# Pairwise-interaction running sum moved into a PSUM bank, with the Vector engine's per-step order in the layer-1 loop rearranged

A Trainium2 kernel in raw Bass, reviewed for correctness before it was run.

## The reference

~~~python
import numpy as np
import jax
import jax.numpy as jnp
def _softmax(x, axis=-1):
    return jax.nn.softmax(x, axis=axis)
def _gelu(x):
    return jax.nn.gelu(x, approximate=True)
def _silu(x):
    return jax.nn.silu(x)
def _sigmoid(x):
    return jax.nn.sigmoid(x)
def _layernorm(x, axis=-1, eps=1e-05):
    m = jnp.mean(x, axis=axis, keepdims=True)
    v = jnp.var(x, axis=axis, keepdims=True)
    return (x - m) / jnp.sqrt(v + eps)
def _scatter_add(tgt, idx, src, axis=0):
    return tgt.at[idx].add(src)
def _segment_sum(src, seg, n):
    return jax.ops.segment_sum(src, seg, n)
kernel_name = 'mk_rec_standalone_d1_rec_r8_8d88cc'
def setup_inputs(seed: int=0):
    np.random.seed(seed)
    _w = jnp.asarray
    def _rec_inputs():
        import jax
        import jax.numpy as jnp
        _rk = jax.random.key(seed)
        r_x = -0.000125008 + 0.999885 * jax.random.normal(jax.random.fold_in(_rk, 1), (2048, 32, 64), jnp.float32)
        return r_x
    r_x = _rec_inputs()
    def _L0_rec_setup():
        import jax, jax.numpy as jnp
        import numpy as np
        B, N_FEAT, D = (2048, 32, 64)
        HID1, HID2, HOF = (1024, 512, 64)
        OUT = 1
        N_PAIRS = N_FEAT * (N_FEAT - 1) // 2
        EPS = 1e-05
        def _batchnorm(h, g, beta):
            m = jnp.mean(h, axis=0)
            v = jnp.var(h, axis=0)
            return g * (h - m) * jax.lax.rsqrt(v + EPS) + beta
        _IU, _JU = np.triu_indices(N_FEAT, k=1)
        key = jax.random.key(seed)
        ks = jax.random.split(key, 16)
        s = 0.02
        return {'x': jax.random.normal(ks[0], (B, N_FEAT, D), dtype=jnp.float32), 'W1': jax.random.normal(ks[1], (N_FEAT * D, HID1), dtype=jnp.float32) * s, 'b1': jnp.zeros((HID1,), jnp.float32), 'g1': jnp.ones((HID1,), jnp.float32), 'beta1': jnp.zeros((HID1,), jnp.float32), 'W2': jax.random.normal(ks[2], (HID1, HID2), dtype=jnp.float32) * s, 'b2': jnp.zeros((HID2,), jnp.float32), 'g2': jnp.ones((HID2,), jnp.float32), 'beta2': jnp.zeros((HID2,), jnp.float32), 'W3': jax.random.normal(ks[3], (HID2, HOF), dtype=jnp.float32) * s, 'b3': jnp.zeros((HOF,), jnp.float32), 'Wc': jax.random.normal(ks[4], (HOF + N_PAIRS, OUT), dtype=jnp.float32) * s, 'bc': jnp.zeros((OUT,), jnp.float32)}
    _L0_rec_all = _L0_rec_setup()
    _L0_rec_in = {k: v for k, v in _L0_rec_all.items() if k in ('W1', 'b1', 'g1', 'beta1', 'W2', 'b2', 'g2', 'beta2', 'W3', 'b3', 'Wc', 'bc')}
    del _L0_rec_all
    return {'r_x': r_x, 'L0_rec_W1': _L0_rec_in['W1'], 'L0_rec_b1': _L0_rec_in['b1'], 'L0_rec_g1': _L0_rec_in['g1'], 'L0_rec_beta1': _L0_rec_in['beta1'], 'L0_rec_W2': _L0_rec_in['W2'], 'L0_rec_b2': _L0_rec_in['b2'], 'L0_rec_g2': _L0_rec_in['g2'], 'L0_rec_beta2': _L0_rec_in['beta2'], 'L0_rec_W3': _L0_rec_in['W3'], 'L0_rec_b3': _L0_rec_in['b3'], 'L0_rec_Wc': _L0_rec_in['Wc'], 'L0_rec_bc': _L0_rec_in['bc']}
def reference(r_x, L0_rec_W1, L0_rec_b1, L0_rec_g1, L0_rec_beta1, L0_rec_W2, L0_rec_b2, L0_rec_g2, L0_rec_beta2, L0_rec_W3, L0_rec_b3, L0_rec_Wc, L0_rec_bc):
    import jax
    import jax.numpy as jnp
    def _L0_rec_ref(x, W1, b1, g1, beta1, W2, b2, g2, beta2, W3, b3, Wc, bc):
        import jax, jax.numpy as jnp
        import numpy as np
        B, N_FEAT, D = (2048, 32, 64)
        HID1, HID2, HOF = (1024, 512, 64)
        OUT = 1
        N_PAIRS = N_FEAT * (N_FEAT - 1) // 2
        EPS = 1e-05
        def _batchnorm(h, g, beta):
            m = jnp.mean(h, axis=0)
            v = jnp.var(h, axis=0)
            return g * (h - m) * jax.lax.rsqrt(v + EPS) + beta
        _IU, _JU = np.triu_indices(N_FEAT, k=1)
        gram = jnp.einsum('bnd,bmd->bnm', x, x)
        pairs = gram[:, _IU, _JU]
        flat = x.reshape(x.shape[0], -1)
        h = _batchnorm(jax.nn.relu(flat @ W1 + b1), g1, beta1)
        h = _batchnorm(jax.nn.relu(h @ W2 + b2), g2, beta2)
        hof = h @ W3 + b3
        inter = jnp.concatenate([hof, pairs], axis=1)
        return inter @ Wc + bc
    y = _L0_rec_ref(r_x, L0_rec_W1, L0_rec_b1, L0_rec_g1, L0_rec_beta1, L0_rec_W2, L0_rec_b2, L0_rec_g2, L0_rec_beta2, L0_rec_W3, L0_rec_b3, L0_rec_Wc, L0_rec_bc)
    return y
_drawn_inputs = setup_inputs
def setup_inputs(seed=0):
    import zlib
    import numpy as np
    out = dict(_drawn_inputs(seed))
    spreads = {'L0_rec_b1': (0.0, 2.0),
     'L0_rec_g1': (1.0, 0.6),
     'L0_rec_beta1': (0.0, 2.0),
     'L0_rec_b2': (0.0, 2.0),
     'L0_rec_g2': (1.0, 0.6),
     'L0_rec_beta2': (0.0, 0.8),
     'L0_rec_b3': (0.0, 2.0)}
    factors = {'L0_rec_W1': 2.777, 'L0_rec_W2': 2.77, 'L0_rec_W3': 2.716}
    for name, (base, spread) in spreads.items():
        noise = np.random.default_rng([zlib.crc32(name.encode()), seed]).standard_normal(out[name].shape)
        drawn = base * np.exp(spread * noise) if base else spread * noise
        out[name] = jnp.asarray(drawn.astype(out[name].dtype))
    for name, factor in factors.items():
        out[name] = (out[name] * factor).astype(out[name].dtype)
    return out
~~~

## The kernel before

This version passed the check below.

~~~python
import concourse.bass as bass
from concourse import mybir
from contextlib import ExitStack
FP32 = mybir.dt.float32
FP32R = mybir.dt.float32r
ALU = mybir.AluOpType
ACT = mybir.ActivationFunctionType
AX = mybir.AxisListType
P = 128
B, NF, D = 2048, 32, 64
F = NF * D
H1, H2, HO = 1024, 512, 64
EPS = 1e-5
NT = 512
TILES = B // NT
KT = F // P
DK = P // NF
HALF = H1 // 2
MT = HALF // P
K2 = H1 // P
M2 = H2 // P
XT_SLOTS = 8
HL_SLOTS = 4
W_STAGE = 4
PROD = 2
BLKS = NT // 32
HB = NT // 2
HALVES = (slice(0, BLKS // 2), slice(BLKS // 2, BLKS))
V_B = TILES + 1
V_END = V_B + TILES
LAG = HL_SLOTS
C_AT = KT - 6
WARM_UP = 22
HALF1_AT = 3 * KT // 4
TURNED_EARLY = KT // 2
def build(nc, x, W1, b1, g1, beta1, W2, b2, g2, beta2, W3, b3, Wc, bc, out):
    ctx = ExitStack()
    with ctx:
        def sb(name, shape, dt=FP32):
            return ctx.enter_context(nc.sbuf_tensor(name, shape, dt))
        def sem(name):
            return ctx.enter_context(nc.semaphore(name))
        w_hl = sb("w_hl", [P, KT, 2, HALF], FP32R)
        x_hl = sb("x_hl", [P, HL_SLOTS, 2, NT], FP32R)
        xT = sb("xT", [P, XT_SLOTS, NT])
        x_raw = sb("x_raw", [P, BLKS, NT])
        h1 = sb("h1", [P, K2, TILES, NT])
        sum_in = sb("sum_in", [P, TILES, NT])
        pair_prod = sb("pair_prod", [P, PROD, NT])
        h2 = x_raw[:, :, :].rearrange("p (m n) c -> p m n c", m=M2)
        c1w2 = x_raw[:, 0, :]
        w2_raw = x_raw[:, 1:1 + K2, :]
        setup = h1[:, K2 - 2, :, :]
        ident = setup[:, 0, 0:P]
        c_full = setup[:, 0, P:2 * P].rearrange("p (j e) -> p j e", e=DK)
        ones = sb("ones", [P, P])
        c_raw = sb("c_raw", [P, NF])
        c_mask = sb("c_mask", [P, DK])
        c_hl = sb("c_hl", [P, 2, P], FP32R)
        NPAR = 3 * K2 + 3 * M2
        par_rows = setup[0:NPAR, 1, 0:P]
        par = sb("par", [P, NPAR])
        b1_c, g1_c, be1_c = (par[:, i * K2:(i + 1) * K2] for i in range(3))
        b2_c, g2_c, be2_c = (par[:, 3 * K2 + i * M2:3 * K2 + (i + 1) * M2] for i in range(3))
        w3 = xT[:, 0, 0:M2 * HO].rearrange("p (m h) -> p m h", m=M2)
        w3p = xT[:, 1, 0:M2 * HO].rearrange("p (m h) -> p m h", m=M2)
        wc_b, b3_b, b3p = (xT[:, 2, i * HO:(i + 1) * HO] for i in range(3))
        y_sb = xT[0:1, XT_SLOTS - TILES:, :]
        bc_b = sb("bc_b", [P, 1])
        w3c = sb("w3c", [P, M2])
        gw = sb("gw", [P, M2])
        bw = sb("bw", [P, M2])
        warm = sb("warm", [P, 1])
        k3 = sb("k3", [P, 1])
        kc = sb("kc", [P, 1])
        st1 = sb("st1", [P, K2, TILES, 6])
        st2 = sb("st2", [P, M2, TILES, 6])
        mv1 = sb("mv1", [P, K2, 2])
        mv2 = sb("mv2", [P, M2, 2])
        ve = sb("ve", [P, K2])
        sd = sb("sd", [P, K2])
        r0 = sb("r0", [P, K2])
        nt = sb("nt", [P, K2])
        a1 = sb("a1", [P, K2])
        c1 = sb("c1", [P, K2])
        b2f = sb("b2f", [P, M2])
        v2 = sb("v2", [P, M2])
        s2 = sb("s2", [P, M2])
        s2s = sb("s2s", [P, 1])
        ps = [ctx.enter_context(nc.psum_tensor(f"ps{i}", [P, NT], FP32)) for i in range(8)]
        ps_par = ps[7][:, 0:NPAR]
        ps_c = ps[6][:, 0:P]
        ps_b2 = ps[7][:, 64:64 + M2]
        ps_y = [ps[4 + n][0:1, :] for n in range(TILES)]
        ps_k = ps[0][0:1, 0:1]
        x_first = sem("x_first")
        x_loaded = sem("x_loaded")
        w_loaded = [sem(f"w_loaded{k}") for k in range(KT)]
        w2_loaded = sem("w2_loaded")
        c_loaded = sem("c_loaded")
        par_loaded = sem("par_loaded")
        l3_loaded = sem("l3_loaded")
        y_stored = sem("y_stored")
        pool_set = sem("pool_set")
        par_turned = sem("par_turned")
        par_ready = sem("par_ready")
        c_split = sem("c_split")
        c_built = sem("c_built")
        c_turned = sem("c_turned")
        x_plus = sem("x_plus")
        turned = sem("turned")
        x_hi = sem("x_hi")
        x_lo = sem("x_lo")
        w_hi = sem("w_hi")
        w_lo = sem("w_lo")
        pe_steps = sem("pe_steps")
        m_done = sem("m_done")
        prod_done = sem("prod_done")
        sum_done = sem("sum_done")
        h1_ready = sem("h1_ready")
        st1_done = sem("st1_done")
        ve_ready = sem("ve_ready")
        sd_ready = sem("sd_ready")
        a1_ready = sem("a1_ready")
        w2_hi = sem("w2_hi")
        w2_lo = sem("w2_lo")
        c1w2_added = sem("c1w2_added")
        h_hi = sem("h_hi")
        h_lo = sem("h_lo")
        pe_steps2 = sem("pe_steps2")
        b2_done = sem("b2_done")
        b2_ready = sem("b2_ready")
        m2_done = sem("m2_done")
        h2_ready = sem("h2_ready")
        h2_added = sem("h2_added")
        v2_ready = sem("v2_ready")
        s2_ready = sem("s2_ready")
        k_done = sem("k_done")
        kc_ready = sem("kc_ready")
        y_done = sem("y_done")
        y_ready = sem("y_ready")
        dve_chain = sem("dve_chain")
        x_v = x.rearrange("(n j g) i d -> n j g (i d)", n=TILES, j=32)
        w1_v = W1.rearrange("(i t e) n -> t i e n", t=KT, e=DK)
        VE = [K2 // 2, K2 // 2] + [1] * M2
        AT_W2 = list(range(TURNED_EARLY + 1, KT, 2))
        def turned_slot(many, k):
            if many and k >= XT_SLOTS:
                return h1[:, MT + (k - XT_SLOTS) // TILES, (k - XT_SLOTS) % TILES, :]
            return xT[:, k % XT_SLOTS, :]
        def w_stage(s, k):
            return h1[:, k // TILES, k % TILES, :] if s == 0 else h1[:, K2 - 2, k % W_STAGE, :]
        def load_x(eng, n, quarters, done, groups=slice(0, BLKS)):
            for q in quarters:
                eng.dma_start(x_raw[32 * q:32 * q + 32, groups, :],
                              x_v[n, :, groups, q * NT:(q + 1) * NT]).then_inc(done, 16)
        def reload_x(eng, v, n, quarters):
            eng.wait_ge(turned, v * KT)
            load_x(eng, n, quarters, x_loaded)
        def row(tiles):
            return tiles.rearrange("p n c -> p (n c)")
        def by_rows(tile):
            return tile.rearrange("p (g j) -> p g j", j=32)
        block = ctx.enter_context(nc.Block())
        @block.sync
        def _(sp):
            def load_w1(s, k):
                if s:
                    sp.wait_ge(w_hi, KT + max(k - W_STAGE + 1, 0))
                    sp.wait_ge(w_lo, KT + max(k - W_STAGE + 1, 0))
                sp.dma_start(w_stage(s, k), w1_v[k, :, :, s * HALF:(s + 1) * HALF]).then_inc(w_loaded[k], 16)
            load_w1(0, 0)
            load_x(sp, 0, (0, 1), x_first, HALVES[0])
            for k in range(1, HALF1_AT):
                load_w1(0, k)
            load_x(sp, 0, (0, 1), x_loaded, HALVES[1])
            for k in range(HALF1_AT, KT):
                load_w1(0, k)
            for i, v in enumerate((b1, g1, beta1)):
                sp.dma_start(par_rows[i * K2:(i + 1) * K2, :],
                             v.rearrange("(m p) -> m p", p=P)).then_inc(par_loaded, 16)
            for i, v in enumerate((b2, g2, beta2)):
                sp.dma_start(par_rows[3 * K2 + i * M2:3 * K2 + (i + 1) * M2, :],
                             v.rearrange("(m p) -> m p", p=P)).then_inc(par_loaded, 16)
            sp.wait_ge(pool_set, 1)
            for i in range(NF - 1):
                at = HO + i * (2 * NF - i - 1) // 2
                src = Wc[at:at + NF - 1 - i, :].rearrange("a o -> o a").to_broadcast([DK, NF - 1 - i])
                sp.dma_start(c_raw[DK * i:DK * i + DK, i + 1:NF], src).then_inc(c_loaded, 16)
            with sp.Fori(1, TILES) as n:
                reload_x(sp, n + 1, n, (0, 1))
            reload_x(sp, V_B, 0, (0, 1))
            sp.wait_ge(c_split, 2)
            for k in range(KT):
                load_w1(1, k)
            with sp.Fori(1, TILES) as n:
                reload_x(sp, n + V_B, n, (0, 1))
            sp.wait_ge(turned, V_END * KT)
            sp.dma_start(w2_raw, W2.rearrange("(k p) n -> p k n", p=P)).then_inc(w2_loaded, 16)
            sp.wait_ge(x_lo, V_END * KT)
            sp.dma_start(w3, W3.rearrange("(m p) h -> p m h", p=P)).then_inc(l3_loaded, 16)
            sp.dma_start(wc_b, Wc[0:HO, :].rearrange("a o -> o a").to_broadcast([P, HO])).then_inc(l3_loaded, 16)
            sp.dma_start(b3_b, b3.rearrange("(o a) -> o a", o=1).to_broadcast([P, HO])).then_inc(l3_loaded, 16)
            sp.dma_start(bc_b[:, :], bc.rearrange("(o a) -> o a", o=1).to_broadcast([P, 1])).then_inc(l3_loaded, 16)
            sp.wait_ge(y_ready, TILES)
            sp.dma_start(out.rearrange("(o c) e -> o (c e)", o=1),
                         y_sb.rearrange("o n c -> o (n c)")).then_inc(y_stored, 16)
            sp.wait_ge(y_stored, 16)
        @block.gpsimd
        def _(pool):
            pool.memset(c_raw[:, :], 0.0).then_inc(pool_set, 1)
            pool.memset(ones[:, :], 1.0).then_inc(pool_set, 1)
            pool.memset(ident, 0.0).then_inc(pool_set, 1)
            pool.wait_ge(pool_set, 3)
            pool.affine_select(out=ident, in_=ident, compare_op=ALU.not_equal, fill=1.0, base=0,
                               pattern=[[-1, P]], channel_multiplier=1).then_inc(pool_set, 1)
            def lo_of_w1(s, k):
                pool.wait_ge(w_loaded[k], 16 * (s + 1))
                pool.wait_ge(w_hi, s * KT + k + 1)
                if s:
                    pool.wait_ge(pe_steps, (V_B - 1) * KT + k + 1)
                pool.tensor_tensor(w_hl[:, k, 1, :], w_stage(s, k),
                                   w_hl[:, k, 0, :].bitcast(FP32), ALU.subtract).then_inc(w_lo, 1)
            def x_plus_lo(v, k):
                pool.wait_ge(x_lo, v * KT + k + 1)
                pool.tensor_tensor(turned_slot(True, k), turned_slot(True, k),
                                   x_hl[:, k % HL_SLOTS, 1, :].bitcast(FP32), ALU.add).then_inc(x_plus, 1)
            for k in range(KT):
                lo_of_w1(0, k)
            with pool.Fori(1, TILES) as n:
                for k in range(KT):
                    x_plus_lo(n + 1, k)
            for k in range(KT):
                lo_of_w1(1, k)
                x_plus_lo(V_B, k)
        @block.scalar
        def _(act):
            load_x(act, 0, (2, 3), x_first, HALVES[0])
            act.wait_ge(pool_set, 2)
            act.copy(warm[:, :], ones[:, 0:1])
            def hi_of_w1(s, k):
                act.wait_ge(w_loaded[k], 16 * (s + 1))
                if s:
                    act.wait_ge(pe_steps, (V_B - 1) * KT + k + 1)
                act.copy(w_hl[:, k, 0, :], w_stage(s, k)).then_inc(w_hi, 1)
            def hi_of_x(v, k, many, cols=slice(0, NT), first=False):
                act.wait_ge(turned, v * KT + k + 1)
                if not (first and k < HL_SLOTS):
                    act.wait_ge(pe_steps, v * KT + k - HL_SLOTS + 1)
                act.copy(x_hl[:, k % HL_SLOTS, 0, cols], turned_slot(many, k)[:, cols]).then_inc(x_hi, 1)
            def relu1(s, v, n):
                for m in range(MT):
                    if m < MT - 1:
                        act.wait_ge(m_done, (v - 2) * (MT - 1) + m + 1)
                    else:
                        act.wait_ge(pe_steps, v * KT)
                    act.activation(h1[:, s * MT + m, n, :], ps[m][:, :], ACT.Relu,
                                   bias=b1_c[:, s * MT + m:s * MT + m + 1]).then_inc(h1_ready, 1)
            def root(n):
                act.wait_ge(ve_ready, n + 1)
                act.activation(sd[:, 0:VE[n]], ve[:, 0:VE[n]], ACT.Sqrt).then_inc(sd_ready, 1)
            def hi_of_w2(k):
                act.wait_ge(a1_ready, 1 + k // (K2 // 2))
                act.wait_ge(w2_loaded, 16)
                act.wait_ge(pe_steps, (V_END - 1) * KT + k + 1)
                act.activation(w_hl[:, k, 0, :], w2_raw[:, k, :], ACT.Copy, scale=a1[:, k:k + 1]).then_inc(w2_hi, 1)
            def hi_of_h1(n, k, first):
                if first:
                    act.wait_ge(pe_steps, (V_END - 1) * KT + K2 + k + 1)
                    if k >= K2 // 2:
                        act.wait_ge(h1_ready, 2 * TILES * MT)
                else:
                    act.wait_ge(pe_steps2, (n - 1) * K2 + k + 1)
                act.copy(w_hl[:, K2 + k, 0, :], h1[:, k, n, :]).then_inc(h_hi, 1)
            def relu2(n):
                for m in range(M2):
                    if m < M2 - 1:
                        act.wait_ge(m2_done, n * (M2 - 1) + m + 1)
                    else:
                        act.wait_ge(pe_steps2, (n + 1) * K2)
                    act.activation(h2[:, m, n, :], ps[m][:, :], ACT.Relu, bias=b2f[:, m:m + 1]).then_inc(h2_ready, 1)
            def tile1(s, v, n, n_next):
                many = s == 0
                for k in range(KT):
                    if k == HL_SLOTS - 1:
                        relu1(s, v, n - 1)
                    hi_of_x(v, k, many)
                    if k == TURNED_EARLY + 1 and n_next is not None:
                        reload_x(act, v + 1, n_next, (2, 3))
                    if n_next is None and k == TURNED_EARLY:
                        root(0)
                    if n_next is None and k in AT_W2:
                        hi_of_w2(AT_W2.index(k))
            for k in range(KT):
                hi_of_w1(0, k)
                if k == TURNED_EARLY - 2:
                    load_x(act, 0, (2, 3), x_loaded, HALVES[1])
                hi_of_x(0, k, True, slice(0, HB), first=True)
            for k in range(KT):
                hi_of_x(1, k, True, slice(HB, NT))
                if k == HL_SLOTS - 1:
                    reload_x(act, 2, 1, (2, 3))
                if k == KT - 2:
                    act.wait_ge(c_built, 2)
                    act.copy(c_hl[:, 0, :], c_full[:, :, :].rearrange("p j e -> p (j e)")).then_inc(c_split, 1)
            act.wait_ge(par_ready, 1)
            act.wait_ge(w_lo, KT)
            with act.Fori(1, TILES - 1) as n:
                tile1(0, n + 1, n, n + 1)
            tile1(0, V_B - 1, TILES - 1, 0)
            for k in range(KT):
                if k == HL_SLOTS - 1:
                    relu1(0, V_B, TILES - 1)
                hi_of_w1(1, k)
                hi_of_x(V_B, k, True)
                if k == TURNED_EARLY + 1:
                    reload_x(act, V_B + 1, 1, (2, 3))
            act.wait_ge(prod_done, TILES * KT - LAG + 1)
            act.wait_ge(w_lo, 2 * KT)
            with act.Fori(1, TILES - 1) as n:
                tile1(1, n + V_B, n, n + 1)
            tile1(1, V_END - 1, TILES - 1, None)
            for k in range(K2 // 2):
                hi_of_h1(0, k, True)
            relu1(1, V_END, TILES - 1)
            for k in range(K2 // 2, K2):
                hi_of_h1(0, k, True)
            root(1)
            for k in range(K2 // 2, K2):
                hi_of_w2(k)
            with act.Fori(1, TILES) as n:
                for k in range(K2):
                    if k == K2 - 1:
                        act.wait_ge(b2_ready, 1)
                        relu2(n - 1)
                    hi_of_h1(n, k, False)
            for m in range(M2):
                act.wait_ge(m2_done, (TILES - 1) * (M2 - 1) + m + 1)
                act.activation(h2[:, m, TILES - 1, :], ps[m][:, :], ACT.Relu, bias=b2f[:, m:m + 1]).then_inc(h2_ready, 1)
                root(2 + m)
            act.wait_ge(kc_ready, 1)
            for n in range(1, TILES, 2):
                act.wait_ge(y_done, n + 1)
                act.activation(y_sb[:, n, :].rearrange("o (j g) -> o g j", g=BLKS), by_rows(ps_y[n]), ACT.Identity,
                               bias=kc[0:1, 0:1]).then_inc(y_ready, 1)
        @block.tensor
        def _(pe):
            def three(acc, w_hi_ap, w_lo_ap, x_hi_ap, x_lo_ap, start, stop):
                pe.matmul(acc, w_hi_ap, x_hi_ap, start=start, stop=False)
                pe.matmul(acc, w_hi_ap, x_lo_ap, start=False, stop=False)
                return pe.matmul(acc, w_lo_ap, x_hi_ap, start=False, stop=stop)
            def tile1(s, v, pairs=None, cols=slice(0, NT), weights_new=False, reuse_banks=True, turn_c=False):
                for k in range(KT):
                    hi, lo = x_hl[:, k % HL_SLOTS, 0, cols], x_hl[:, k % HL_SLOTS, 1, cols]
                    pe.wait_ge(x_hi, v * KT + k + 1)
                    pe.wait_ge(x_lo, v * KT + k + 1)
                    if weights_new:
                        pe.wait_ge(w_hi, s * KT + k + 1)
                        pe.wait_ge(w_lo, s * KT + k + 1)
                    for m in range(MT):
                        if k == 0 and reuse_banks:
                            pe.wait_ge(h1_ready, (v - 2) * MT + m + 1)
                        wc = slice(m * P, (m + 1) * P)
                        mm = three(ps[m][:, cols], w_hl[:, k, 0, wc], w_hl[:, k, 1, wc], hi, lo, k == 0, k == KT - 1)
                        if k == KT - 1 and m < MT - 1 and cols.stop == NT:
                            mm.then_inc(m_done, 1)
                    if pairs is not None:
                        if not isinstance(pairs, int) or pairs or k >= 2:
                            pe.wait_ge(prod_done, pairs * KT + k - 1)
                        elif k == 0:
                            pe.wait_ge(c_split, 2)
                        pe.matmul(ps[4 + k % 2][:, :], c_hl[:, 0, :], hi, start=True, stop=False)
                        mm = pe.matmul(ps[4 + k % 2][:, :], c_hl[:, 1, :], hi, start=False, stop=True)
                    mm.then_inc(pe_steps, 1)
                    if turn_c and k == C_AT + 1:
                        pe.wait_ge(c_built, 1)
                        pe.transpose(ps_c, c_full[:, :, :].rearrange("p j e -> p (j e)"), ident).then_inc(c_turned, 1)
            pe.wait_ge(pool_set, 2)
            pe.wait_ge(w_loaded[0], 16)
            for _ in range(WARM_UP):
                pe.matmul(ps[7][:, 0:P], ones[:, :], ones[:, :], start=True, stop=True)
            tile1(0, 0, cols=slice(0, HB), weights_new=True, reuse_banks=False)
            pe.wait_ge(pool_set, 4)
            pe.wait_ge(par_loaded, 96)
            pe.transpose(ps_par, par_rows, ident[0:NPAR, 0:NPAR]).then_inc(par_turned, 1)
            tile1(0, 1, cols=slice(HB, NT), reuse_banks=False, turn_c=True)
            tile1(0, 2, pairs=0)
            with pe.Fori(2, TILES) as n:
                tile1(0, n + 1, pairs=n - 1)
            tile1(1, V_B, pairs=TILES - 1, weights_new=True)
            with pe.Fori(1, TILES) as n:
                tile1(1, n + V_B)
            def step2(n, k, first, m_from=0, m_to=M2):
                pe.wait_ge(h_hi, n * K2 + k + 1)
                pe.wait_ge(h_lo, n * K2 + k + 1)
                if first:
                    pe.wait_ge(w2_hi, k + 1)
                    pe.wait_ge(w2_lo, k + 1)
                for m in range(m_from, m_to):
                    if k == 0:
                        if first:
                            pe.wait_ge(h1_ready, (2 * TILES - 1) * MT + m + 1)
                        else:
                            pe.wait_ge(h2_ready, (n - 1) * M2 + m + 1)
                    cols = slice(m * P, (m + 1) * P)
                    mm = three(ps[m][:, :], w_hl[:, k, 0, cols], w_hl[:, k, 1, cols],
                               w_hl[:, K2 + k, 0, :], w_hl[:, K2 + k, 1, :], k == 0, k == K2 - 1)
                    if k == K2 - 1 and (m < M2 - 1 or m_from):
                        mm.then_inc(m2_done, 1)
                    elif m == M2 - 1 and not m_from:
                        mm.then_inc(pe_steps2, 1)
            for k in range(K2):
                step2(0, k, True)
                if k == K2 - 2:
                    pe.wait_ge(c1w2_added, K2)
                    for m in range(M2):
                        mm = pe.matmul(ps_b2[:, m:m + 1], c1w2[:, m * P:(m + 1) * P], ones[:, 0:1],
                                       start=True, stop=True)
                    mm.then_inc(b2_done, 1)
            with pe.Fori(1, TILES - 1) as n:
                for k in range(K2):
                    step2(n, k, False)
            for m in range(M2):
                for k in range(K2):
                    step2(TILES - 1, k, False, m, m + 1)
            for n in range(TILES):
                pe.wait_ge(h2_added, M2 - 2 + n + 1)
                pe.matmul(ps_y[n], ones[:, 0:1], sum_in[:, n, :], start=True, stop=False)
            pe.wait_ge(v2_ready, 1)
            for n in range(TILES):
                pe.matmul(ps_y[n], v2[:, M2 - 1:M2], h2[:, M2 - 1, n, :], start=False, stop=True).then_inc(y_done, 1)
                if n == 0:
                    pe.wait_ge(s2_ready, 1)
                    pe.matmul(ps_k, s2s[:, 0:1], ones[:, 0:1], start=True, stop=True).then_inc(k_done, 1)
        @block.vector
        def _(dve):
            chain = [0]
            def link(ins):
                chain[0] += 1
                ins.then_inc(dve_chain, 1)
                dve.wait_ge(dve_chain, chain[0])
            def build_c():
                dve.wait_ge(pool_set, 4)
                link(dve.tensor_reduce(c_mask[:, :], ident.rearrange("p (i e) -> p e i", e=DK), AX.X, ALU.max))
                dve.wait_ge(c_loaded, 16 * (NF - 1))
                for e in range(DK):
                    last = dve.tensor_scalar(c_full[:, :, e], c_raw[:, :], c_mask[:, e:e + 1], 0.5, ALU.mult, ALU.mult)
                last.then_inc(c_built, 1)
            def add_transpose_of_c():
                dve.wait_ge(c_turned, 1)
                c_rows = c_full[:, :, :].rearrange("p j e -> p (j e)")
                dve.tensor_tensor(c_rows, c_rows, ps_c, ALU.add).then_inc(c_built, 1)
                dve.wait_ge(c_split, 1)
                dve.tensor_tensor(c_hl[:, 1, :], c_full[:, :, :].rearrange("p j e -> p (j e)"),
                                  c_hl[:, 0, :].bitcast(FP32), ALU.subtract).then_inc(c_split, 1)
            def turn(v, k, many, half=None, reused=True, pairs_prev=None):
                if k == 0:
                    if half == 0:
                        dve.wait_ge(x_first, 64)
                    else:
                        dve.wait_ge(x_loaded, v * 64)
                if not many and k >= XT_SLOTS:
                    dve.wait_ge(x_lo, v * KT + k - XT_SLOTS + 1)
                elif reused:
                    dve.wait_ge(x_lo, (v - 1) * KT + (k if many or pairs_prev is not None else k + XT_SLOTS) + 1)
                    if pairs_prev is not None:
                        dve.wait_ge(prod_done, pairs_prev * KT + k + 1)
                g = slice(0, BLKS) if half is None else slice(half * BLKS // 2, (half + 1) * BLKS // 2)
                cols = slice(g.start * 32, g.stop * 32)
                dve.transpose(turned_slot(many, k)[:, cols],
                              x_raw[:, g, :].rearrange("p b (i d) -> p b i d", d=D)[:, :, :, DK * k:DK * k + DK]
                              ).then_inc(turned, 1)
            def lo_of_x(v, k, many, cols, first):
                dve.wait_ge(x_hi, v * KT + k + 1)
                if not (first and k < HL_SLOTS):
                    dve.wait_ge(pe_steps, v * KT + k - HL_SLOTS + 1)
                dve.tensor_tensor(x_hl[:, k % HL_SLOTS, 1, cols], turned_slot(many, k)[:, cols],
                                  x_hl[:, k % HL_SLOTS, 0, cols].bitcast(FP32), ALU.subtract).then_inc(x_lo, 1)
            def product(v, n, pairs, k):
                first = isinstance(pairs, int) and pairs == 0
                dve.wait_ge(pe_steps, v * KT + k + 1)
                if k > PROD or (k and not first):
                    dve.wait_ge(sum_done, pairs * (KT - 1) + max(k - PROD, 0))
                dve.wait_ge(x_plus, pairs * KT + k + 1)
                dst = sum_in[:, n, :] if k == 0 else pair_prod[:, k % PROD, :]
                dve.tensor_tensor(dst, ps[4 + k % 2][:, :], turned_slot(True, k), ALU.mult).then_inc(prod_done, 1)
            def add_up(n, pairs, k):
                dve.wait_ge(prod_done, pairs * KT + k + 1)
                if k >= 2:
                    dve.wait_ge(sum_done, pairs * (KT - 1) + k - 1)
                dve.tensor_tensor(sum_in[:, n, :], sum_in[:, n, :], pair_prod[:, k % PROD, :],
                                  ALU.add).then_inc(sum_done, 1)
            def stats1(s, v, n, m):
                dve.wait_ge(h1_ready, (v - 2) * MT + m + 1)
                dve.bn_stats(st1[:, s * MT + m, n, :], h1[:, s * MT + m, n, :]).then_inc(st1_done, 1)
            def tile1(v, many, half=None, now=None, before=None, stats=None, many_next=True, last=False,
                      turned_before=1):
                cols = slice(0, NT) if half is None else slice(half * HB, (half + 1) * HB)
                for k in range(KT):
                    if k < LAG and before:
                        product(v - 1, *before, KT + k - LAG)
                    if k >= LAG and now:
                        product(v, *now, k - LAG)
                    lo_of_x(v, k, many, cols, half == 0)
                    for kk in (2 * k + 1, 2 * k + 2):
                        if turned_before <= kk < KT and half != 1:
                            turn(v, kk, many, half, half is None, before and before[1])
                    if half == 0 and k >= HALF1_AT:
                        for kk in range(KT * (k - HALF1_AT) // (KT - HALF1_AT),
                                        KT * (k + 1 - HALF1_AT) // (KT - HALF1_AT)):
                            turn(1, kk, True, 1, False)
                    if half == 1 and k >= KT - 3:
                        turn(v + 1, k - KT + 3, True)
                    elif half is None and k == KT - 1 and not last:
                        turn(v + 1, 0, many_next, None, True, now and now[1])
                    if k <= LAG and before:
                        add_up(*before, KT + k - LAG - 1)
                    if k >= LAG + 2 and now:
                        add_up(*now, k - LAG - 1)
                    if stats and HL_SLOTS <= k < HL_SLOTS + MT:
                        stats1(stats[0], v, stats[1], k - HL_SLOTS)
                    if half == 1 and k == KT // 2:
                        dve.wait_ge(par_turned, 1)
                        dve.tensor_copy(par[:, :], ps_par).then_inc(par_ready, 1)
                    if half == 1 and k == C_AT:
                        build_c()
                    if half == 1 and k == KT - 2:
                        add_transpose_of_c()
                    if last and k < MT:
                        aggregate1(k)
                    if last and k == TURNED_EARLY:
                        fold_scale(g1_c, be1_c, mv1, a1, c1, 0, MT, 0).then_inc(a1_ready, 1)
                    if last and k in AT_W2:
                        lo_of_w2(AT_W2.index(k))
                        add_c1w2(AT_W2.index(k))
            def aggregate1(m):
                dve.wait_ge(st1_done, (m // MT + 1) * TILES * MT)
                link(dve.bn_aggr(mv1[:, m, :], st1[:, m, :, :].rearrange("p t s -> p (t s)")))
            def fold_scale(g, be, mv, a, c, lo, hi, batch):
                w = hi - lo
                dve.tensor_scalar(ve[:, 0:w], mv[:, lo:hi, 1], EPS, None, ALU.add).then_inc(ve_ready, 1)
                dve.wait_ge(sd_ready, batch + 1)
                link(dve.reciprocal(r0[:, 0:w], sd[:, 0:w]))
                link(dve.tensor_tensor(nt[:, 0:w], r0[:, 0:w], r0[:, 0:w], ALU.mult))
                link(dve.tensor_tensor(nt[:, 0:w], nt[:, 0:w], ve[:, 0:w], ALU.mult))
                link(dve.tensor_scalar(nt[:, 0:w], nt[:, 0:w], -0.5, 1.5, ALU.mult, ALU.add))
                link(dve.tensor_tensor(nt[:, 0:w], nt[:, 0:w], r0[:, 0:w], ALU.mult))
                link(dve.tensor_tensor(a[:, lo:hi], nt[:, 0:w], g[:, lo:hi], ALU.mult))
                link(dve.tensor_tensor(nt[:, 0:w], mv[:, lo:hi, 0], a[:, lo:hi], ALU.mult))
                return dve.tensor_tensor(c[:, lo:hi], be[:, lo:hi], nt[:, 0:w], ALU.subtract)
            def lo_of_w2(k):
                dve.wait_ge(w2_hi, k + 1)
                dve.scalar_tensor_tensor(w_hl[:, k, 1, :], w2_raw[:, k, :], a1[:, k:k + 1],
                                         w_hl[:, k, 0, :].bitcast(FP32), ALU.mult, ALU.subtract).then_inc(w2_lo, 1)
            def add_c1w2(k):
                if k == 0:
                    ins = dve.tensor_scalar(c1w2, w2_raw[:, 0, :], c1[:, 0:1], None, ALU.mult)
                else:
                    dve.wait_ge(c1w2_added, k)
                    ins = dve.scalar_tensor_tensor(c1w2, w2_raw[:, k, :], c1[:, k:k + 1], c1w2, ALU.mult, ALU.add)
                ins.then_inc(c1w2_added, 1)
            def lo_of_h1(n, k):
                dve.wait_ge(h_hi, n * K2 + k + 1)
                dve.tensor_tensor(w_hl[:, K2 + k, 1, :], h1[:, k, n, :], w_hl[:, K2 + k, 0, :].bitcast(FP32),
                                  ALU.subtract).then_inc(h_lo, 1)
            turn(0, 0, True, 0, False)
            tile1(0, True, half=0)
            tile1(1, True, half=1)
            tile1(2, True, now=(1, 0), stats=(0, 0), turned_before=3)
            with dve.Fori(2, TILES) as n:
                tile1(n + 1, True, now=(n, n - 1), before=(n - 1, n - 2), stats=(0, n - 1))
            tile1(V_B, True, now=(0, TILES - 1), before=(TILES - 1, TILES - 2), stats=(0, TILES - 1), many_next=False)
            tile1(V_B + 1, False, before=(0, TILES - 1), stats=(1, 0), many_next=False)
            with dve.Fori(2, TILES - 1) as n:
                tile1(n + V_B, False, stats=(1, n - 1), many_next=False)
            tile1(V_END - 1, False, stats=(1, TILES - 2), last=True)
            for k in range(K2 // 2):
                lo_of_h1(0, k)
            for m in range(MT):
                stats1(1, V_END, TILES - 1, m)
            for m in range(MT, K2):
                aggregate1(m)
            fold_scale(g1_c, be1_c, mv1, a1, c1, MT, K2, 1).then_inc(a1_ready, 1)
            for k in range(K2 // 2, K2):
                lo_of_w2(k)
                lo_of_h1(0, k)
            for k in range(K2 // 2, K2):
                add_c1w2(k)
            dve.wait_ge(b2_done, 1)
            dve.tensor_tensor(b2f[:, :], ps_b2, b2_c, ALU.add).then_inc(b2_ready, 1)
            def stats2(n, m):
                dve.wait_ge(h2_ready, n * M2 + m + 1)
                return dve.bn_stats(st2[:, m, n, :], h2[:, m, n, :])
            with dve.Fori(1, TILES) as n:
                for k in range(K2 - 1):
                    lo_of_h1(n, k)
                for m in range(M2):
                    stats2(n - 1, m)
                lo_of_h1(n, K2 - 1)
            dve.wait_ge(l3_loaded, 64)
            wc_m = wc_b.rearrange("p (m h) -> p m h", m=1).to_broadcast([P, M2, HO])
            link(dve.tensor_tensor(w3p, w3, wc_m, ALU.mult))
            link(dve.tensor_reduce(w3c[:, :], w3p, AX.X, ALU.add))
            link(dve.tensor_tensor(b3p, b3_b, wc_b, ALU.mult))
            link(dve.tensor_reduce(k3[:, :], b3p, AX.X, ALU.add))
            link(dve.tensor_tensor(k3[:, :], k3[:, :], bc_b[:, :], ALU.add))
            link(dve.tensor_tensor(gw[:, :], g2_c, w3c[:, :], ALU.mult))
            link(dve.tensor_tensor(bw[:, :], be2_c, w3c[:, :], ALU.mult))
            for m in range(M2):
                link(stats2(TILES - 1, m))
                link(dve.bn_aggr(mv2[:, m, :], st2[:, m, :, :].rearrange("p t s -> p (t s)")))
                dve.tensor_scalar(ve[:, 0:1], mv2[:, m, 1:2], EPS, None, ALU.add).then_inc(ve_ready, 1)
                dve.wait_ge(sd_ready, 3 + m)
                link(dve.reciprocal(r0[:, 0:1], sd[:, 0:1]))
                link(dve.tensor_scalar(nt[:, 0:1], r0[:, 0:1], r0[:, 0:1], ve[:, 0:1], ALU.mult, ALU.mult))
                link(dve.tensor_scalar(nt[:, 0:1], nt[:, 0:1], -0.5, 1.5, ALU.mult, ALU.add))
                dve.tensor_scalar(v2[:, m:m + 1], nt[:, 0:1], r0[:, 0:1], gw[:, m:m + 1], ALU.mult,
                                  ALU.mult).then_inc(v2_ready if m == M2 - 1 else dve_chain, 1)
                if m == M2 - 1:
                    dve.wait_ge(v2_ready, 1)
                else:
                    chain[0] += 1
                    dve.wait_ge(dve_chain, chain[0])
                    for at in [slice(0, TILES)] if m < M2 - 2 else [slice(n, n + 1) for n in range(TILES)]:
                        if m and at.start == 0:
                            dve.wait_ge(h2_added, m)
                        dve.scalar_tensor_tensor(row(sum_in[:, at, :]), row(h2[:, m, at, :]), v2[:, m:m + 1],
                                                 row(sum_in[:, at, :]), ALU.mult, ALU.add).then_inc(h2_added, 1)
                link(dve.tensor_scalar(s2[:, m:m + 1], mv2[:, m, 0:1], v2[:, m:m + 1], bw[:, m:m + 1],
                                       ALU.mult, ALU.subtract))
            dve.tensor_reduce(s2s[:, :], s2[:, :], AX.X, ALU.add).then_inc(s2_ready, 1)
            dve.wait_ge(k_done, 1)
            dve.tensor_tensor(kc[0:1, :], k3[0:1, :], ps_k, ALU.subtract).then_inc(kc_ready, 1)
            dve.wait_ge(kc_ready, 1)
            for n in range(0, TILES, 2):
                dve.wait_ge(y_done, n + 1)
                dve.tensor_scalar(y_sb[:, n, :].rearrange("o (j g) -> o g j", g=BLKS), by_rows(ps_y[n]), kc[0:1, 0:1],
                                  None, ALU.add).then_inc(y_ready, 1)
_INS = ['r_x', 'L0_rec_W1', 'L0_rec_b1', 'L0_rec_g1', 'L0_rec_beta1', 'L0_rec_W2', 'L0_rec_b2', 'L0_rec_g2',
        'L0_rec_beta2', 'L0_rec_W3', 'L0_rec_b3', 'L0_rec_Wc', 'L0_rec_bc']
_OUTS = [((B, 1), 'float32')]
def kernel(**inputs):
    import numpy as _np
    import concourse.bacc as _bacc
    from concourse import mybir as _mybir
    from concourse.bass_utils import run_bass_kernel_spmd as _run
    nc = _bacc.Bacc("TRN2", target_bir_lowering=False, num_devices=1)
    arrays, args = {}, []
    for name in _INS:
        a = _np.ascontiguousarray(inputs[name])
        arrays[f"in_{name}_dram"] = a
        args.append(nc.dram_tensor(f"in_{name}_dram", a.shape, _mybir.dt.from_np(a.dtype), kind="ExternalInput").ap())
    for i, (shape, dtype) in enumerate(_OUTS):
        dt = _mybir.dt.from_np(_np.dtype(dtype))
        args.append(nc.dram_tensor(f"out_{i}_dram", shape, dt, kind="ExternalOutput").ap())
    build(nc, *args)
    r = _run(nc, [arrays], core_ids=[0])
    got = tuple(r.results[0][f"out_{i}_dram"] for i in range(len(_OUTS)))
    return got[0]
~~~

## The change

The running sum of the pair products is held in PSUM bank 6, idle once the transpose of C has been read. Only the last addition of each tile writes `sum_in`, so the intermediate adds no longer take two SBUF inputs. The Vector engine now issues the low half of x before the product of four steps earlier, so the matmuls receive their operand sooner. An explicit wait on `x_plus` replaces the protection of the x_hl slot that the old order gave.

~~~diff
--- before.py
+++ after.py
@@ -89,8 +89,9 @@
         s2s = sb("s2s", [P, 1])
         ps = [ctx.enter_context(nc.psum_tensor(f"ps{i}", [P, NT], FP32)) for i in range(8)]
         ps_par = ps[7][:, 0:NPAR]
         ps_c = ps[6][:, 0:P]
+        ps_sum = ps[6][:, :]
         ps_b2 = ps[7][:, 64:64 + M2]
         ps_y = [ps[4 + n][0:1, :] for n in range(TILES)]
         ps_k = ps[0][0:1, 0:1]
         x_first = sem("x_first")
@@ -469,27 +470,29 @@
                 cols = slice(g.start * 32, g.stop * 32)
                 dve.transpose(turned_slot(many, k)[:, cols],
                               x_raw[:, g, :].rearrange("p b (i d) -> p b i d", d=D)[:, :, :, DK * k:DK * k + DK]
                               ).then_inc(turned, 1)
-            def lo_of_x(v, k, many, cols, first):
+            def lo_of_x(v, k, many, cols, first, plus):
+                if plus is not None:
+                    dve.wait_ge(x_plus, plus)
                 dve.wait_ge(x_hi, v * KT + k + 1)
                 if not (first and k < HL_SLOTS):
                     dve.wait_ge(pe_steps, v * KT + k - HL_SLOTS + 1)
                 dve.tensor_tensor(x_hl[:, k % HL_SLOTS, 1, cols], turned_slot(many, k)[:, cols],
                                   x_hl[:, k % HL_SLOTS, 0, cols].bitcast(FP32), ALU.subtract).then_inc(x_lo, 1)
             def product(v, n, pairs, k):
                 first = isinstance(pairs, int) and pairs == 0
                 dve.wait_ge(pe_steps, v * KT + k + 1)
-                if k > PROD or (k and not first):
+                if k > PROD or not first:
                     dve.wait_ge(sum_done, pairs * (KT - 1) + max(k - PROD, 0))
                 dve.wait_ge(x_plus, pairs * KT + k + 1)
-                dst = sum_in[:, n, :] if k == 0 else pair_prod[:, k % PROD, :]
+                dst = ps_sum if k == 0 else pair_prod[:, k % PROD, :]
                 dve.tensor_tensor(dst, ps[4 + k % 2][:, :], turned_slot(True, k), ALU.mult).then_inc(prod_done, 1)
             def add_up(n, pairs, k):
                 dve.wait_ge(prod_done, pairs * KT + k + 1)
                 if k >= 2:
                     dve.wait_ge(sum_done, pairs * (KT - 1) + k - 1)
-                dve.tensor_tensor(sum_in[:, n, :], sum_in[:, n, :], pair_prod[:, k % PROD, :],
+                dve.tensor_tensor(ps_sum if k < KT - 1 else sum_in[:, n, :], ps_sum, pair_prod[:, k % PROD, :],
                                   ALU.add).then_inc(sum_done, 1)
             def stats1(s, v, n, m):
                 dve.wait_ge(h1_ready, (v - 2) * MT + m + 1)
                 dve.bn_stats(st1[:, s * MT + m, n, :], h1[:, s * MT + m, n, :]).then_inc(st1_done, 1)
@@ -497,12 +500,20 @@
                       turned_before=1):
                 cols = slice(0, NT) if half is None else slice(half * HB, (half + 1) * HB)
                 for k in range(KT):
                     if k < LAG and before:
+                        plus = before[1] * KT + KT + k - LAG + 1
+                    elif k >= LAG and now:
+                        plus = now[1] * KT + k - LAG + 1
+                    else:
+                        plus = None
+                    lo_of_x(v, k, many, cols, half == 0, plus)
+                    if k == LAG and before:
+                        add_up(*before, KT - 1)
+                    if k < LAG and before:
                         product(v - 1, *before, KT + k - LAG)
                     if k >= LAG and now:
                         product(v, *now, k - LAG)
-                    lo_of_x(v, k, many, cols, half == 0)
                     for kk in (2 * k + 1, 2 * k + 2):
                         if turned_before <= kk < KT and half != 1:
                             turn(v, kk, many, half, half is None, before and before[1])
                     if half == 0 and k >= HALF1_AT:
@@ -512,9 +523,9 @@
                     if half == 1 and k >= KT - 3:
                         turn(v + 1, k - KT + 3, True)
                     elif half is None and k == KT - 1 and not last:
                         turn(v + 1, 0, many_next, None, True, now and now[1])
-                    if k <= LAG and before:
+                    if k < LAG and before:
                         add_up(*before, KT + k - LAG - 1)
                     if k >= LAG + 2 and now:
                         add_up(*now, k - LAG - 1)
                     if stats and HL_SLOTS <= k < HL_SLOTS + MT:
~~~

## The check

The check is the build for the chip, then a run in the instruction-level simulator with its race detector on. The run must end, and the outputs must be finite and agree with the reference within bounds. The ways it can end:

A. it passes
B. a data race: two accesses to the same memory (SBUF, PSUM or DRAM) that nothing orders, a PSUM bank conflict among them
C. a semaphore race: a wait that different increments can meet, or an increment or clear that is not ordered with a wait and can change what the wait sees
D. deadlock or hang: instructions wait on each other for ever, whether the build finds the cycle, the simulator stops, or the run times out
E. NaN or inf turns up in an output or on the way
F. wrong values: finite, but they differ from the reference by more than the check allows
G. a read of memory that was never written or still holds another tile's data, or an access out of bounds
H. the build refuses the kernel: no space, an operand or instruction that the hardware rules do not allow, or a check of the builder such as low-precision accumulation
I. the chip stops the program with an error

## The review, before the run

Constants: KT = 16, TILES = 4, LAG = HL_SLOTS = 4, V_B = 5. The Vector engine forms products in visits 2 to 5, each running four steps late. Products 12 to 15 of a tile therefore fall in steps 0 to 3 of the next visit.

**Bank 6.** `ps_c` is written by the PE transpose in visit 1 and read by `add_transpose_of_c`. That read is closed before `ps_sum` is written, because DVE then waits for `c_split` 1, which ACT raises only after `c_built` 2. During the pair phase PE writes banks 0 to 5, and ACT reads banks 0 to 3. `ps_y[2]` reuses bank 6 much later, behind `h2_added`. No bank conflict found.

**Running sum.** Product 0 overwrites `ps_sum`, and `if k > PROD or not first` makes it wait for `sum_done >= pairs * 15`. That count includes the previous tile's add 15, now issued at k = 4 before product 0. Adds 1 to 10 fall at k = 6..15, adds 11 to 14 at k = 0..3 of the next visit, and add 15 at k = 4. That is 15 per tile, as the waits assume. `pair_prod` reuse after two products is still covered.

**x_hl low slot.** Pool reads slot k%4 in `x_plus_lo`. The new `plus` equals the `x_plus` count in the matching product: `now[1]*16 + k - 3`, or `before[1]*16 + 13 + k`. Safe.

**Operands.** Each DVE op has one PSUM input, and outputs are fp32. The order of additions is unchanged, so the numerics hold. Every byte of `sum_in` is still written before use.

**Order of waits.** This deserves the least trust, because `lo_of_x(v, k)` now precedes `product(v - 1, *before, KT + k - LAG)`. `lo_of_x` waits for `x_hi >= v*16 + k + 1`, so every product now also depends on ACT having done `hi_of_x(v, k)`.

In visits 3 to 5 this is harmless. `hi_of_x(v, 0)` needs `pe_steps >= 16v - 3`, which is PE step 12 of the previous visit. That step needs only product 10, issued at k = 14. `relu1` at k = 3 needs PE step 15, hence product 13. That product is issued at k = 1, after `hi_of_x(v, 1)`, which ACT does before `relu1`.

Visit 6 is different. Between visits 5 and 6 ACT executes the unchanged line `act.wait_ge(prod_done, TILES * KT - LAG + 1)`, a wait for 61. It stops `relu1(1, ...)` from overwriting h1 slots that still hold turned x.

- Products before DVE's visit 6: three full tiles give 48, and products 0 to 11 of pair index 3 give 12, so 60 in all.
- The 61st is `product(5, 0, 3, 12)`, in step 0 of `tile1(V_B + 1, False, before=(0, TILES - 1), ...)`.
- In the old order that product came first in the step. Now `lo_of_x(6, 0)` precedes it and waits for `x_hi >= 97`.
- ACT has made 6 × 16 = 96 increments of `x_hi`. The 97th is `hi_of_x(6, 0)`, behind its wait for `prod_done` 61.

DVE waits for ACT's 97th `x_hi`, and ACT waits for DVE's 61st `prod_done`. No other engine increments either semaphore. PE cannot help: at step 14 of visit 5 it also waits for `prod_done >= 3*16 + 13 = 61`. The cycle depends on program order alone, so it occurs on every run. The wait would have to move past ACT's first `hi_of_x` of visit 6, or product 12 of this visit would have to stay ahead of `lo_of_x`.

Nothing earlier appears to race or read unwritten data, so the stall should be the first failure.

A 2%, B 2%, C 1%, D 93%, E 0%, F 1%, G 0%, H 1%, I 0%

Forecast: D

## The result

The version deadlocked.

~~~text
DeadlockException: Deadlock detected!
simulate(): machine quiescent with 9 timeline(s) still parked — deadlock:
  core 0 I-2780: parked on DeviceAcquire { device: Engine { engine: PE, component: WAIT_STAGE }, role: OTHER, parts: DeviceParts { mask: 65535, mode: 0 } }
  core 0 I-2780: parked on SemWait { wait: SyncWait { sync_type: semaphore, id: 137, ant_name: Some("prod_done"), wait_mode: sem_ge_imm, wait_value: Some(61), wait_reg: None }, receive_overhead_ns: 29 }
  core 0 I-2781: parked on DeviceAcquire { device: Engine { engine: PE, component: WAIT_STAGE }, role: OTHER, parts: DeviceParts { mask: 65535, mode: 0 } }
  core 0 I-2784: parked on DeviceAcquire { device: Engine { engine: PE, component: WAIT_STAGE }, role: OTHER, parts: DeviceParts { mask: 65535, mode: 0 } }
  core 0 I-4573: parked on SemWait { wait: SyncWait { sync_type: semaphore, id: 131, ant_name: Some("x_hi"), wait_mode: sem_ge_imm, wait_value: Some(97), wait_reg: None }, receive_overhead_ns: 11 }
  core 0 I-5269: parked on SemWait { wait: SyncWait { sync_type: semaphore, id: 96, ant_name: Some("barrier_Pool_Activation_PE_DVE_SP_gather"), wait_mode: sem_ge_imm, wait_value: Some(4), wait_reg: None }, receive_overhead_ns: 8 }
  core 0 I-5275: parked on SemWait { wait: SyncWait { sync_type: semaphore, id: 130, ant_name: Some("turned"), wait_mode: sem_ge_reg, wait_value: None, wait_reg: Some("SP_tmp_191") }, receive_overhead_ns: 0 }
  core 0 I-906: parked on SemWait { wait: SyncWait { sync_type: semaphore, id: 137, ant_name: Some("prod_done"), wait_mode: sem_ge_imm, wait_value: Some(61), wait_reg: None }, receive_overhead_ns: 4 }
  Core 0: DVE waits for ACT, ACT waits for DVE.
  The program has branches, so an instruction said to be still to come may never run.
  Core 0: DVE is stuck at I-4573 (EventSemaphore, just before kernel.py:480): x_hi (Sem131) is 96 and must be >= 97. ACT I-922 (TensorCopy, kernel.py:251) would add 1, but comes 5 instructions after I-906, where ACT is stuck; 31 more instructions would add to it.
  Core 0: ACT is stuck at I-906 (EventSemaphore, just after kernel.py:251): prod_done (Sem137) is 60 and must be >= 61. DVE I-4578 (TensorTensor, kernel.py:489) would add 1, but comes 3 instructions after I-4573, where DVE is stuck; 3 more instructions would add to it.
  Core 0: PE is stuck at I-2780 (Matmult, kernel.py:373): prod_done (Sem137) is 60 and must be >= 61. DVE I-4578 (TensorTensor, kernel.py:489) would add 1, but comes 3 instructions after I-4573, where DVE is stuck; 3 more instructions would add to it.
[cut]
~~~

## The repair

A later version passed the same check. Against the failing version:

~~~diff
--- before.py
+++ after.py
@@ -250,6 +250,8 @@
                     act.wait_ge(pe_steps, v * KT + k - HL_SLOTS + 1)
                 act.copy(x_hl[:, k % HL_SLOTS, 0, cols], turned_slot(many, k)[:, cols]).then_inc(x_hi, 1)
             def relu1(s, v, n):
+                if s:
+                    act.wait_ge(prod_done, TILES * KT - LAG + 1)
                 for m in range(MT):
                     if m < MT - 1:
                         act.wait_ge(m_done, (v - 2) * (MT - 1) + m + 1)
@@ -316,7 +318,6 @@
                 hi_of_x(V_B, k, True)
                 if k == TURNED_EARLY + 1:
                     reload_x(act, V_B + 1, 1, (2, 3))
-            act.wait_ge(prod_done, TILES * KT - LAG + 1)
             act.wait_ge(w_lo, 2 * KT)
             with act.Fori(1, TILES - 1) as n:
                 tile1(1, n + V_B, n, n + 1)
~~~

## Which parts matter

Each of these was run through the same check:

- only the part of the repair at lines 253 to 253 (from `for m in range(MT):`) of the failing version: deadlocked, as before
- only the part of the repair at lines 319 to 319 (from `act.wait_ge(prod_done, TILES * KT - LAG + 1)`) of the failing version: passed the check

## Why

The fault is the new place of `lo_of_x(v, k, many, cols, half == 0, plus)`, ahead of `product(v - 1, *before, KT + k - LAG)` in the Vector engine's `tile1`. It meets a wait of the Scalar engine that the change left alone: `act.wait_ge(prod_done, TILES * KT - LAG + 1)`, which is 64 - 4 + 1 = 61.

**Code order on ACT.** After the loop for visit 5 (`V_B`) comes the wait for `prod_done` 61. The first `hi_of_x` of visit 6 follows it, inside `tile1(1, n + V_B, n, n + 1)`. Visits 0 to 5 give 6 × 16 = 96 increments of `x_hi`, so the 97th lies behind the wait.

**Code order on DVE.** Products run four steps late. Before visit 6, three whole tiles give 48 increments of `prod_done`, and products 0 to 11 of the last tile give 12, so 60 in all. At step 0 of `tile1(V_B + 1, False, before=(0, TILES - 1), ...)`, `lo_of_x` comes first and waits for `x_hi` of at least 6·16 + 0 + 1 = 97. The 61st product comes after it. Before the change the product came first.

DVE therefore waits for an increment that ACT makes only after its wait, and ACT waits for an increment that DVE makes only after its own. The message gives exactly these numbers: `x_hi (Sem131) is 96 and must be >= 97` and `prod_done (Sem137) is 60 and must be >= 61`. Besides the first missing product, `3 more instructions would add to it`, which are products 13 to 15.

PE is parked on the same 61. That is step 14 of visit 5, through `pe.wait_ge(prod_done, pairs * KT + k - 1)`: 48 + 14 - 1. It is a bystander, because product 12 needs `pe_steps` 93, which PE's step 12 has already given. The new wait on `x_plus` stands before the `x_hi` wait inside `lo_of_x`, so DVE had passed it.

**The repair.** The runs of parts decide. Removing the wait from its place before the loop passes alone. Adding `if s: act.wait_ge(prod_done, ...)` to `relu1` while the old wait stays deadlocks as before, because ACT stops before its first `relu1` with `s` = 1. The removal is the cure: `hi_of_x` of visit 6 can then run, DVE passes `lo_of_x`, and product 12 follows.

The removed wait kept `relu1(1, 6, 0)` from overwriting turned x that a late product still reads. It writes `h1[:, 4 + m, 0, :]`, and of the last four products' slots it meets only `h1[:, 5, 0, :]`, read by product 12. That order survives the removal. The first wait in this `relu1` is `m_done` of at least 4·3 + 1 = 13. PE makes that increment in step 15 of visit 5, after its own step 14 wait for `prod_done` 61. The guard in `relu1` therefore repeats an order that already holds. In the full repair it does no harm, since it comes at step 3, after `hi_of_x` of steps 0 to 2.

Both passing versions keep the running sum in bank 6, the `plus` argument, the moved `add_up` and the new order of calls. None of these needed repair.

The evidence does not settle whether the new order is faster. Putting product 12 back ahead of `lo_of_x` in that visit, with the ACT wait kept, was not run.

## On a chip

A chip would hang too: the two semaphore waits form a cycle by program order alone, with no dependence on timing. This rests on the code and on the Trainium skill, "Debugging Trainium Hangs", which gives an unsatisfiable set of semaphore waits as one of the kernel-level causes of a hang and describes how such an execute ends in the runtime's timeout. No chip run is shown.

## The review in hindsight

The review was right on the outcome and on the cycle. The deciding step was to leave the uniform visits 3 to 5, which it closed with PE's step counts, and go to the boundary where ACT has an extra wait. There it counted 60 products against 61 and 96 `x_hi` increments against 97. The tool's message carries the same four numbers.

Its account of the remedy has a real flaw. It says "The wait would have to move past ACT's first `hi_of_x` of visit 6, or product 12 of this visit would have to stay ahead of `lo_of_x`." Deleting the wait was enough, as the run of that part shows. The review takes the wait to be what "stops `relu1(1, ...)` from overwriting h1 slots", without asking what else orders the two.

The answer was in its own text: PE "also waits for `prod_done >= 3*16 + 13 = 61`" at step 14. The `m_done` that `relu1` waits for is raised by PE one step later, so product 12 is already ordered before the overwrite.

## What to carry to other kernels

When a call that waits on another engine is moved ahead of a call that signals that engine, list every wait on that signal, including single waits that stand between loops. At each boundary between phases, count the increments issued before it on each side; here 60 against 61 and 96 against 97 showed the cycle without a run. Before moving or keeping a guard wait, trace whether another engine's semaphore already carries the same order, since here `m_done` carried it, behind PE's own wait for `prod_done` 61, and removing the wait alone passed the check.
